# A change to a kernel

A Trainium2 kernel in raw Bass. Each change is traced through the code before it is run; then its result is given, and at the end why.

## The inputs

From the reference program:

~~~python
kernel_name = 'mk_sandwich_d1_jaxref_r4_866f90'
~~~

The reference program's inputs, by name, type and shape:

~~~text
L0_attn_hidden_states: float32 [8, 512, 512]
L0_attn_q_w: float32 [512, 512]
L0_attn_q_b: float32 [512]
L0_attn_k_w: float32 [32, 512]
L0_attn_k_b: float32 [32]
L0_attn_v_w: float32 [32, 512]
L0_attn_v_b: float32 [32]
L0_attn_o_w: float32 [512, 512]
L0_attn_o_b: float32 [512]
L0_ffn_router_weight: float32 [8, 512]
L0_ffn_gate_up_proj: float32 [8, 704, 512]
L0_ffn_down_proj: float32 [8, 512, 352]
L0_ffn_sh_gate_w: float32 [1408, 512]
L0_ffn_sh_up_w: float32 [1408, 512]
L0_ffn_sh_down_w: float32 [512, 1408]
L0_ffn_shared_gate_w: float32 [1, 512]
~~~

## The kernel

This version passes the check below. Parts that the changes do not touch are left out, as marked.

~~~python
import concourse.bass as bass
from concourse import mybir
from contextlib import ExitStack
F32 = mybir.dt.float32
F32R = mybir.dt.float32r
BF16 = mybir.dt.bfloat16
I32 = mybir.dt.int32
U32 = mybir.dt.uint32
ALU = mybir.AluOpType
ACT = mybir.ActivationFunctionType
AX_X = mybir.AxisListType.X
P = 128
S = 512
NB = 8
D = 512
C = D // P
QT = S // P
H = 16
HD = D // H
# ... lines 20 to 27 left out
TS = 512
# ... lines 29 to 32 left out
PLACE_COLUMN = [sum(PLACE_BLOCKS[:p]) for p in range(len(PLACE_WIDTH) + 1)]
# ... lines 34 to 36 left out
PLACE_OF = [*range(LOOPED), FULL, 8, FULL + 6, 9, FULL + 5, 10, FULL + 4, 11, FULL + 3, 12, FULL + 2, 13, FULL + 1, 14, 15]
# ... lines 38 to 57 left out
        self.engine, self.sem, self.n = engine, sem, 0
# ... lines 59 to 62 left out
class InverseStd:
    STEPS = 4 * NEWTON + 1
# ... lines 65 to 99 left out
    def refine(self, n):
        zero, three_halves = self.constants[:, 0, :], self.constants[:, 1, :]
        a, b, y = self.t[:, 0, :], self.t[:, 1, :], self.t[:, 2, :]
        at = self.STEPS * n
        self.nc.gpsimd.wait_ge(self.guessed, n + 1)
        def step(out, in0, in1, op):
            nonlocal at
            at += 1
            self.nc.gpsimd.tensor_tensor(out, in0, in1, op).then_inc(self.newton, 1)
            self.nc.gpsimd.wait_ge(self.newton, at)
# ... lines 110 to 117 left out
def build_attention(nc, x, wq, wvk, wo, wr, qb, vkb, ob, x1_out, xn_out, xnT_out, logits, idf, idb, mask, norm_constants):
    ctx = ExitStack()
    with ctx:
# ... lines 121 to 136 left out
        xn2 = sb("xn2", [P, QT, D])
# ... lines 138 to 142 left out
        Qs = sb("Qs", [QK + 1, H, S], F32R)
        KsS = sb("KsS", [QK, S], F32R)
        KsT = sb("KsT", [QK + 1, S], F32R)
        V = sb("V", [P, QT, HD])
        ones_f = sb("ones_f", [P, QT, HD])
# ... lines 148 to 157 left out
        bank = [ctx.enter_context(nc.psum_tensor(f"at_bank{i}", [P, 512], F32)) for i in range(8)]
        S_ps, T_ps = bank[0:3], bank[4:7]
        AV_ps, F_ps = bank[3], bank[7]
        xn2_moved = sem("xn2_moved")
        w_in, w_hi, w_split = [sem("w_in0"), sem("w_in1"), xn2_moved, sem("w_in3")], sem("w_hi"), sem("w_split")
        WEIGHTS = [(x_res[:, :, 0:2 * HD], wvk_s, wvk), (y[:], wq_s, wq), (xn2[:], wo_s, wo),
                   (x_res[:, :, 2 * HD:2 * HD + R], wr_s, wr)]
        b_in = sem("b_in")
        x_in_s, x_res_s = sem("x_in_s"), sem("x_res_s")
        q_moved = [sem(f"q_moved{c}") for c in range(C)]
        q_spilled = [sem(f"q_spilled{c}") for c in range(C)]
        kS_moved, kT_moved = sem("kS_moved"), sem("kT_moved")
        row_moved = [sem(f"row_moved{r}") for r in range(2)]
        q_dram = nc.dram_tensor("q_dram", (2, C, P, S), F32, kind="Internal").ap()
        x1_stored, xnT_stored = sem("x1_stored"), sem("xnT_stored")
        scores, rows_ps, shifted = sem("scores"), sem("rows_ps"), sem("shifted")
        summed, mixed, projected = sem("summed"), sem("mixed"), sem("projected")
        xT1_ps, qkv_ps, v_ps, xT2_ps = sem("xT1_ps"), sem("qkv_ps"), sem("v_ps"), sem("xT2_ps")
        rt_ps, lg_ps = sem("rt_ps"), sem("lg_ps")
        vk_scaled, vk_high, max_ready = sem("vk_scaled"), sem("vk_high"), sem("max_ready")
        sums_taken, inverted, spread, mixed_taken = sem("sums_taken"), sem("inverted"), sem("spread"), sem("mixed_taken")
        xT1_lo, xT2_lo, qkv_lo, v_ready, y_ready, lg_ready = (sem("xT1_lo"), sem("xT2_lo"), sem("qkv_lo"),
                                                              sem("v_ready"), sem("y_ready"), sem("lg_ready"))
        pt_ready, row_taken, OT_hi = sem("pt_ready"), sem("row_taken"), sem("OT_hi")
        xT1_hi, xT2_hi, qkv_hi, lgT_ready = sem("xT1_hi"), sem("xT2_hi"), sem("qkv_hi"), sem("lgT_ready")
        x_normed, y_normed, xn_ready = sem("x_normed"), sem("y_normed"), sem("xn_ready")
        pt_masked, OT_lo, x1_ready, made = sem("pt_masked"), sem("OT_lo"), sem("x1_ready"), sem("made")
        S_UNITS = [((2, 0), (0, (QT - 1) * P)), ((3, 0),), ((1, 0),)]
        T_UNITS = [((0, 0),), ((3, 0), (1, P)), ((2, 0),)]
        TOFF = [0, (QT + 1) * P, 2 * QT * P, QT * P]
        TFROM = [0, QT * P, 2 * QT * P]
        TW = [QT * P, QT * P, 2 * P]
# ... lines 190 to 196 stand in the diff
            return not isinstance(n, int) or 0 <= n < NB
        def group(b, s, steps):
            n = b if s >= HG + 1 else b - 1
            return (n, steps[s]) if s in steps and has(n) else (None, None)
        block = ctx.enter_context(nc.Block())
        def turns(engine, turn):
            turn(0)
            turn(1)
            with engine.Fori(2, NB - 2) as b:
                turn(b)
            for b in range(NB - 2, NB + 2):
                turn(b)
        def seq(dram, b):
            return dram[bass.ds(b, 1)].rearrange("o p t d -> p (o t) d")
        @block.sync
        def _(sp):
            sp.dma_start(x_in[:], seq(x, 0)).then_inc(x_in_s, 16)
            for part, (staged, _, dram) in enumerate(WEIGHTS[0:2]):
                sp.dma_start(staged, dram).then_inc(w_in[part], 16)
            sp.dma_start(qb_s[:], qb).then_inc(b_in, 16)
            sp.dma_start(vkb_s[:], vkb).then_inc(b_in, 16)
            sp.dma_start(ob_s[:], ob.partition_broadcast(P)).then_inc(b_in, 16)
            for part, (staged, _, dram) in enumerate(WEIGHTS[2:4]):
                sp.dma_start(staged, dram).then_inc(w_in[2 + part], 16)
            def spill_q(n, c):
                sp.wait_ge(qkv_lo, 5 * n + 2 + c)
                for half in range(2):
                    sp.dma_start(q_dram[half, c], q_h[c % 2][half][:].bitcast(F32)).then_inc(q_spilled[c], 16)
            def move_k(n, Ks, moved):
                for at, half in ((0, 0), (1, 0), (2, 1)):
                    sp.dma_start(Ks[HD * at:HD * at + HD, :].bitcast(F32),
                                  vk_h[half][HD:2 * HD, :].bitcast(F32)).then_inc(moved, 16)
            def move_q(n, c):
                if has(n - 1):
                    sp.wait_ge(shifted, 3 * (H * (n - 1) + HG * (c + 1)))
                sp.wait_ge(q_spilled[c], 32 * n + 32)
                for at, half in ((0, 0), (1, 1), (2, 0)):
                    sp.dma_start(Qs[HD * at:HD * at + HD, HG * c:HG * (c + 1), :].bitcast(F32),
# ... lines 235 to 237 left out
            sp.wait_ge(qkv_lo, 1)
            move_k(0, KsS, kS_moved)
            move_k(0, KsT, kT_moved)
            spill_q(0, 0)
            spill_q(0, 1)
            move_q(0, 0)
            move_q(0, 1)
            sp.wait_ge(w_split, 6)
            def move_row(b, s):
                n, h = head(b, s, 1)
                if has(n):
                    sp.wait_ge(row_taken, H * n + h + 1)
                    sp.dma_start(Qs[QK:QK + 1, h, :].bitcast(F32),
                                 row[:, h % 2, :].bitcast(F32)).then_inc(row_moved[h % 2], 16)
            def turn(b):
                for s in range(H):
                    if s == H - 1 and has(b + 1):
                        sp.wait_ge(scores, 3 * H * (b + 1))
                        move_k(b + 1, KsS, kS_moved)
                    move_row(b, s)
                    if s == 0 and has(b):
                        spill_q(b, 2)
                    if s == 1 and has(b):
                        move_q(b, 2)
                        spill_q(b, 3)
                    if s == 2 and has(b):
                        if has(b - 1):
# ... lines 265 to 271 stand in the diff
                                         xT[half][:].bitcast(F32)).then_inc(xnT_stored, 16)
                        sp.dma_start(seq(xn_out, b - 2), xn2[:]).then_inc(xn2_moved, 16)
                    if s == 6 and has(b - 1):
                        if has(b - 2):
                            sp.wait_ge(x1_ready, QT * (b - 1))
                        sp.dma_start(x_res[:], seq(x, b - 1)).then_inc(x_res_s, 16)
                    if s == 11 and has(b + 2):
                        sp.wait_ge(xT1_ps, C * (b + 2))
                        sp.dma_start(x_in[:], seq(x, b + 2)).then_inc(x_in_s, 16)
                    if s == 13 and has(b + 1):
                        spill_q(b + 1, 0)
                    if s == 14:
                        if has(b + 1):
                            move_q(b + 1, 0)
                            spill_q(b + 1, 1)
                        if has(b - 1):
                            sp.wait_ge(x1_ready, QT * b)
                            sp.dma_start(seq(x1_out, b - 1), y[:]).then_inc(x1_stored, 16)
                    if s == 15 and has(b + 1):
                        move_q(b + 1, 1)
            turns(sp, turn)
            sp.wait_ge(x1_stored, 16 * NB)
            sp.wait_ge(xnT_stored, 32 * NB)
            sp.wait_ge(xn2_moved, 16 * NB + 16)
        @block.tensor
        def _(pe):
# ... lines 298 to 313 left out
            def transpose_maxima(n, h):
                pe.wait_ge(max_ready, 3 * (H * n + h) + 3)
                nc.tensor.transpose(AV_ps[0:QT, 0:P], nmax[:, h % 2, :], idf[:]).then_inc(rows_ps, 1)
            def query_scores(b, s):
# ... lines 318 to 321 left out
                n, h = head(b, s, 1)
                for units in ((0,), (1, 2)):
                    for u in units:
                        if has(n):
                            pe.wait_ge(max_ready, 3 * (H * n + h) + u + 1)
# ... lines 327 to 334 left out
            def key_scores(n, h, before):
                if h == 0:
                    pe.wait_ge(kT_moved, 48 * n + 48)
                pe.wait_ge(row_moved[h % 2], 8 * H * n + 16 * (h // 2) + 16)
                for tb, tiles in enumerate(T_UNITS):
                    if has(before[0]):
                        pe.wait_ge(pt_ready, 3 * (H * before[0] + before[1]) + tb + 1)
                    for j, col in tiles:
                        w = (QT - j) * P
                        last = nc.tensor.matmul(T_ps[tb][:, col:col + w], KsT[:, j * P:(j + 1) * P], Qs[:, h, j * P:S],
                                                start=((j, col) == tiles[0]), stop=((j, col) == tiles[-1]))
                    last.then_inc(shifted, 1)
            def over_keys(weights, g, tiles):
                for j in tiles:
                    for k in range(HG):
                        last = nc.tensor.matmul(AV_ps[HD * k:HD * k + HD, j * P:S], weights[:, j, :],
                                                PT[g % 2][:, k, TOFF[j]:TOFF[j] + (QT - j) * P],
                                                start=(j == 0), stop=(j == QT - 1), tile_position=(0, HD * k))
                return last
            def begin_values(b, s):
                n, g = group(b, s, SUM_STEP)
                if g is not None:
                    pe.wait_ge(pt_masked, H * n + HG * (g + 1))
                    if g > 0:
                        pe.wait_ge(mixed_taken, C * n + g)
                    elif has(n - 1):
# ... lines 361 to 381 stand in the diff
                    if has(b):
                        pe.wait_ge(qkv_lo, 5 * b + 5)
                else:
                    pe.wait_ge(xT2_lo, C * n + c)
                transpose_x(xn2, c, F_ps, xT2_ps)
            def x_to_columns(n, c):
                if c == 0:
                    pe.wait_ge(x_normed, QT * n + QT)
                    pe.wait_ge(v_ready, n)
                    if has(n - 2):
                        pe.wait_ge(y_ready, QT * (n - 1))
                else:
                    pe.wait_ge(xT1_lo, C * n + c)
                transpose_x(x_in, c, F_ps, xT1_ps)
            def first_filler(b, s):
                if s in Q_STEP:
                    n = b if s == 0 else b + 1
# ... lines 399 to 414 stand in the diff
                    last.then_inc(lg_ps, 1)
                if 5 <= s < 5 + QT and has(b - 1):
                    i = s - 5
                    if i > 0:
                        pe.wait_ge(y_ready, QT * (b - 1) + i)
# ... lines 420 to 426 stand in the diff
                            last = nc.tensor.matmul(F_ps[:], OT[j][:, c, i * P:(i + 1) * P], wo_s[k][:, c, :],
                                                    start=(c == 0 and n == 0), stop=(c == C - 1 and n == 2))
                    last.then_inc(projected, 1)
                if s in (9, 10) and has(b + 1):
                    x_to_columns(b + 1, 2 * s - 18)
                if s == 11 and has(b + 1):
# ... lines 433 to 446 stand in the diff
                                                idf[0:HD, 0:HD], start=True, stop=True)
                    last.then_inc(v_ps, 1)
            pe.wait_ge(made, 3)
            pe.wait_ge(x_normed, QT)
            for c in range(C):
                transpose_x(x_in, c, bank[4 + c], xT1_ps)
            pe.wait_ge(xT1_lo, C)
            pe.wait_ge(w_split, 3)
            project_vk(bank[0])
            pe.wait_ge(w_split, 4)
            for c in range(C - 1):
# ... lines 458 to 485 stand in the diff
        def _(dve):
            def low_x(n, c, ps, hi_sem, lo_sem):
                dve.wait_ge(hi_sem, C * n + c + 1)
                nc.vector.tensor_tensor(xT[1][:, c, :], ps[:], xT[0][:, c, :].bitcast(F32),
                                        ALU.subtract).then_inc(lo_sem, 1)
            def low_vk(n):
                dve.wait_ge(qkv_hi, 5 * n + 1)
                if has(n - 1):
                    dve.wait_ge(kS_moved, 48 * n)
                    dve.wait_ge(kT_moved, 48 * n)
                nc.vector.tensor_copy(vk_h[0][:], vk[:]).then_inc(vk_high, 1)
                dve.wait_ge(vk_high, n + 1)
                nc.vector.tensor_tensor(vk_h[1][:], vk[:], vk_h[0][:].bitcast(F32),
                                        ALU.subtract).then_inc(qkv_lo, 1)
            def low_q(n, c, ps):
                dve.wait_ge(qkv_hi, 5 * n + c + 2)
                nc.vector.scalar_tensor_tensor(out=q_h[c % 2][1][:], in0=ps[:], scalar=qb_s[:, c:c + 1],
                                               in1=q_h[c % 2][0][:].bitcast(F32), op0=ALU.add,
                                               op1=ALU.subtract).then_inc(qkv_lo, 1)
            dve.wait_ge(x_in_s, 16)
            for i in range(QT):
                norm[0].row_stats(x_in, i)
            norm[0].await_stats(0)
            norm[0].aggregate()
# ... lines 510 to 516 left out
            dve.wait_ge(w_split, 1)
            nc.vector.tensor_tensor(vkbs_s[:], vkb_s[:], vks_s[:], ALU.mult).then_inc(w_split, 1)
            def low_weights(part):
                staged, halves, _ = WEIGHTS[part]
                dve.wait_ge(w_hi, part + 1)
                nc.vector.tensor_tensor(halves[1][:], staged, halves[0][:].bitcast(F32), ALU.subtract).then_inc(w_split, 1)
            low_weights(0)
            low_weights(1)
            for c in range(C):
                low_x(0, c, bank[4 + c], xT1_hi, xT1_lo)
            low_weights(2)
            low_weights(3)
            low_vk(0)
            for c in range(C - 1):
                low_q(0, c, bank[1 + c])
            def maximum(b, s, u):
                if not has(b):
                    return
                dve.wait_ge(scores, 3 * (H * b + s) + u + 1)
                for i, col in S_UNITS[u]:
                    last = nc.vector.tensor_reduce(nmax[:, s % 2, i:i + 1], S_ps[u][:, col:col + (i + 1) * P],
                                                   AX_X, ALU.max, negate=True)
                last.then_inc(max_ready, 1)
            def first_low(b, s):
                if s in Q_STEP:
# ... lines 542 to 550 stand in the diff
                if 5 <= s < 5 + QT and has(b - 1):
                    i = s - 5
                    if i == 0 and has(b - 2):
                        dve.wait_ge(x1_stored, 16 * (b - 1))
                        dve.wait_ge(xn_ready, QT * (b - 1))
                    dve.wait_ge(projected, QT * (b - 1) + i + 1)
                    nc.vector.tensor_tensor(y[:, i, :], F_ps[:], ob_s[:], ALU.add).then_inc(y_ready, 1)
                if s in (9, 10) and has(b + 1):
                    low_x(b + 1, 2 * s - 18, F_ps, xT1_hi, xT1_lo)
# ... lines 560 to 567 stand in the diff
                if s == 4 and has(b):
                    dve.wait_ge(v_ps, b + 1)
                    nc.vector.tensor_copy(V[:], F_ps[:, 0:QT * HD].rearrange("p (t d) -> p t d", t=QT)).then_inc(v_ready, 1)
            def take_sums(b, s):
                n, g = group(b, s, SUM_STEP)
                if g is not None:
                    dve.wait_ge(summed, C * n + g + 1)
                    nc.vector.transpose(sums_T[:], AV_ps[:]).then_inc(sums_taken, 1)
            def invert_sums(b, s):
                n, g = group(b, s - 1, SUM_STEP)
                if g is not None:
                    dve.wait_ge(sums_taken, C * n + g + 1)
                    nc.vector.reciprocal(over_T[:], sums_T[:].rearrange("p (t q) -> p t q", q=HD)[:, :, 0]
                                         ).then_inc(inverted, 1)
            def spread_inverses(b, s):
                n, g = group(b, s - 1, SUM_STEP)
                if g is not None:
                    dve.wait_ge(inverted, C * n + g + 1)
                    nc.vector.transpose(over_sum[:].rearrange("p (t q) -> p t q", q=HD),
                                        over_T[:].unsqueeze(2).to_broadcast([P, S // HD, HD])).then_inc(spread, 1)
            def scale_mixed(b, s):
                n, g = group(b, s, MIX_STEP)
                if g is not None:
                    dve.wait_ge(mixed, C * n + g + 1)
# ... lines 592 to 594 left out
                    elif has(n - 1):
                        dve.wait_ge(OT_lo, C * n)
                    nc.vector.tensor_tensor(mixed_f[:], AV_ps[:], over_sum[:], ALU.mult).then_inc(mixed_taken, 1)
            def norm_steps(b, s, at):
                x_, projection, x1_ = norm
                if has(b + 1):
                    if 1 <= s < 1 + QT and at == 3:
                        dve.wait_ge(x_in_s, 16 * (b + 2))
                        x_.row_stats(x_in, s - 1)
                    if (s, at) == (5, 0):
                        x_.await_stats(b + 1)
                    if (s, at) == (5, 1):
                        x_.aggregate()
                    if (s, at) == (5, 2):
                        x_.halve(b + 1)
                    if (s, at) == (5, 3):
                        x_.shift_bits(b + 1)
                    if (s, at) == (6, 0):
                        x_.guess(b + 1)
                if has(b - 1):
                    if 6 <= s < 6 + QT and at == 0:
                        dve.wait_ge(y_ready, QT * (b - 1) + s - 5)
                        projection.row_stats(y, s - 6)
                    if (s, at) == (9, 1):
                        projection.await_stats(b - 1)
                    if (s, at) == (9, 2):
                        projection.aggregate()
                    if (s, at) == (9, 3):
                        projection.halve(b - 1)
                    if (s, at) == (10, 0):
# ... lines 625 to 643 stand in the diff
                    maximum(b, s, 0)
                    norm_steps(b, s, 0)
                    invert_sums(b, s)
# ... lines 647 to 653 stand in the diff
                        second_low(b, s)
                    else:
                        maximum(b, s, 2)
                        norm_steps(b, s, 2)
                        first_low(b, s)
                    take_sums(b, s)
                    scale_mixed(b, s)
                    take_v(b, s)
                    norm_steps(b, s, 3)
            turns(dve, turn)
        @block.scalar
        def _(act):
            def normalize(dst, src, k, n, i, done):
                act.wait_ge(norm[k].ready, n + 1)
                nc.scalar.activation(dst[:, i, :], src[:, i, :], ACT.Identity, bias=norm[k].bias[:, i:i + 1],
                                     scale=norm[k].rstd[:, i:i + 1]).then_inc(done, 1)
            def high_x(n, c, ps, ps_sem, hi_sem):
                act.wait_ge(ps_sem, C * n + c + 1)
                nc.scalar.activation(xT[0][:, c, :], ps[:], ACT.Copy).then_inc(hi_sem, 1)
            def scale_vk(n, ps):
                act.wait_ge(qkv_ps, 5 * n + 1)
                nc.scalar.activation(vk[:], ps[0:2 * HD, :], ACT.Identity, bias=vkbs_s[:],
                                     scale=vks_s[:]).then_inc(qkv_hi, 1)
            def high_q(n, c, ps):
# ... lines 678 to 680 left out
                elif has(n - 1):
# ... lines 682 to 689 left out
            for i in range(QT):
                normalize(x_in, x_in, 0, 0, i, x_normed)
            for c in range(C):
                high_x(0, c, bank[4 + c], xT1_ps, xT1_hi)
# ... lines 694 to 700 left out
            def exponentials(b, s, tb):
                n, h = head(b, s, 3)
                if not has(n):
                    return
                g = h // HG
                act.wait_ge(shifted, 3 * (H * n + h) + tb + 1)
                if h % HG == 0 and tb == 0:
                    if g >= 2:
                        act.wait_ge(mixed, C * n + g - 1)
                    elif has(n - 1):
                        act.wait_ge(mixed, C * n + g - 1)
                nc.scalar.activation(PT[g % 2][:, h % HG, TFROM[tb]:TFROM[tb] + TW[tb]],
                                     T_ps[tb][:, 0:TW[tb]], ACT.Exp).then_inc(pt_ready, 1)
            def take_row(b, s):
                n, h = head(b, s, 1)
                if has(n):
                    act.wait_ge(rows_ps, H * n + h + 1)
                    if h >= 2:
                        act.wait_ge(row_moved[h % 2], 8 * H * n + 16 * (h // 2))
                    elif has(n - 1):
                        act.wait_ge(row_moved[h % 2], 8 * H * n)
                    nc.scalar.activation(row[:, h % 2, :], AV_ps[0:QT, 0:P], ACT.Copy).then_inc(row_taken, 1)
            def first_high(b, s):
                if s in Q_STEP:
# ... lines 725 to 735 stand in the diff
                    if s == 9 and has(b - 2):
                        act.wait_ge(xnT_stored, 32 * (b - 1))
                    high_x(b + 1, 2 * s - 18, F_ps, xT1_ps, xT1_hi)
# ... lines 739 to 746 stand in the diff
                n, g = group(b, s - 1, MIX_STEP)
                if g is not None:
                    act.wait_ge(mixed_taken, C * n + g + 1)
                    if g == 0 and has(n - 1):
                        act.wait_ge(projected, QT * n)
                    nc.scalar.activation(OT[0][:, g, :], mixed_f[:], ACT.Copy).then_inc(OT_hi, 1)
            def turn(b):
                for s in range(H):
                    exponentials(b, s, 0)
                    take_row(b, s)
                    high_mixed(b, s)
                    exponentials(b, s, 1)
                    if s in PAIRED:
                        first_high(b, s)
                        exponentials(b, s, 2)
                        second_high(b, s)
                    else:
                        exponentials(b, s, 2)
                        first_high(b, s)
                    if s in (7, 8) and has(b + 1):
                        for i in range(2 * s - 14, 2 * s - 12):
                            normalize(x_in, x_in, 0, b + 1, i, x_normed)
# ... lines 769 to 780 stand in the diff
        def _(pool):
            nc.gpsimd.memset(norm_constants[:, 0, :], 0.0)
            nc.gpsimd.memset(norm_constants[:, 1, :], 1.5)
            nc.gpsimd.memset(idf[:], 0.0)
            nc.gpsimd.memset(ones_f[:], 1.0)
            nc.gpsimd.memset(mask_f[:], 0.0).then_inc(made, 1)
            pool.wait_ge(made, 1)
            nc.gpsimd.affine_select(out=idf[:], in_=idf[:], compare_op=ALU.not_equal, fill=1.0, base=0,
                                    pattern=[[-1, P]], channel_multiplier=1)
            nc.gpsimd.affine_select(out=mask_f[:], in_=mask_f[:], compare_op=ALU.is_ge, fill=MASKED, base=0,
                                    pattern=[[-1, P]], channel_multiplier=1).then_inc(made, 1)
            pool.wait_ge(made, 2)
            for k in range(2):
                nc.gpsimd.tensor_copy(idb[:, k, :], idf[:])
                last = nc.gpsimd.tensor_copy(mask[:, k, :], mask_f[:])
            last.then_inc(made, 1)
            norm[0].refine(0)
            def mask_later_keys(b, s):
                n, h = head(b, s, 3)
                if not has(n):
                    return
                pt = PT[h // HG % 2][:, h % HG, :]
                diagonals = pt.rearrange("p (t q) -> p t q", q=P)[:, 0:2 * QT + 1:QT, :]
                exps = 3 * (H * n + h) + 3
# ... lines 805 to 809 left out
                nc.gpsimd.affine_select(out=pt[:, TOFF[1]:TOFF[1] + P], in_=pt[:, TOFF[1]:TOFF[1] + P],
                                        compare_op=ALU.is_ge, fill=0.0, base=0, pattern=[[1, P]],
                                        channel_multiplier=-1).then_inc(pt_masked, 1)
            def low_mixed(b, s):
                n, g = group(b, s - 1, MIX_STEP)
                if g is not None:
                    pool.wait_ge(OT_hi, C * n + g + 1)
                    nc.gpsimd.tensor_tensor(OT[1][:, g, :], mixed_f[:], OT[0][:, g, :].bitcast(F32),
                                            ALU.subtract).then_inc(OT_lo, 1)
            def add_residual(n, i):
                pool.wait_ge(x_res_s, 16 * n + 16)
                pool.wait_ge(y_normed, QT * n + i + 1)
                nc.gpsimd.tensor_tensor(y[:, i, :], y[:, i, :], x_res[:, i, :], ALU.add).then_inc(x1_ready, 1)
            def turn(b):
                for s in range(H):
                    if s == 6 and has(b + 1):
                        norm[0].refine(b + 1)
                    if s == 10 and has(b - 1):
                        norm[1].refine(b - 1)
                    if s == 12 and has(b - 1):
                        add_residual(b - 1, 2)
                        add_residual(b - 1, 3)
                    low_mixed(b, s)
                    mask_later_keys(b, s)
# ... lines 834 to 840 stand in the diff
    ctx = ExitStack()
    with ctx:
        def sb(name, shape, dt=F32):
            return ctx.enter_context(nc.sbuf_tensor("ro_" + name, shape, dt, align_bytes=line_of(shape, dt)))
        def sem(name):
            return ctx.enter_context(nc.semaphore("ro_" + name))
        first_place = sb("first_place", [P, E])
        expert_no = sb("expert_no", [P, E])
        place_no = sb("place_no", [P, NT])
        place_base = sb("place_base", [P, NT])
        tile_place = sb("tile_place", [P, NT])
        lane_no = sb("lane_no", [P, P])
        column_no = sb("column_no", [P, SC])
        token_no = sb("token_no", [P, NTT])
        before = sb("before", [P, P], BF16)
        ones = sb("ones", [P, P], BF16)
        top = sb("top", [P, 4, NTT])
        inv = sb("inv", [P, NTT])
        prob = sb("prob", [P, NTT, E])
        t1 = sb("t1", [P, NTT, E])
        t2 = sb("t2", [P, NTT, E])
        pick = [sb(f"pick{k}", [P, NTT, E]) for k in range(2)]
        picked = sb("picked", [P, NTT, E], BF16)
        count = [sb(f"count{k}", [P, NTT, E]) for k in range(2)]
# ... lines 865 to 1042 left out
class GatedProducts:
# ... lines 1044 to 1059 left out
    def down(self, n, c, weights, tiles=QT, tiles_before=None):
        pe, m = self.pe, self.rows[c]
        if c == 0:
            pe.wait_ge(self.s["out_taken"], QT * n if tiles_before is None else tiles_before)
# ... lines 1064 to 1077 left out
def high_x(nc, n, c, xT, gate_up_ps, s, w=TS):
    nc.scalar.wait_ge(s["xT_done"], C * n + c + 1)
    nc.scalar.activation(xT[0][:, c, 0:w], gate_up_ps[1 - c // 2][c % 2][:, 0:w], ACT.Copy).then_inc(s["xT_hi"], 1)
def low_x(nc, n, c, xT, gate_up_ps, s, w=TS):
    nc.vector.wait_ge(s["xT_hi"], C * n + c + 1)
    nc.vector.tensor_tensor(xT[1][:, c, 0:w], gate_up_ps[1 - c // 2][c % 2][:, 0:w], xT[0][:, c, 0:w].bitcast(F32),
                            ALU.subtract).then_inc(s["xT_lo"], 1)
# ... lines 1085 to 1089 left out
def gate_times_up(nc, n, c, rows, silu, act, gate_up_ps, s, w=TS, tiles_before=None):
# ... lines 1091 to 1097 left out
    else:
        nc.vector.wait_ge(s["out_done"], QT * n if tiles_before is None else tiles_before)
# ... lines 1100 to 1105 left out
class ExpertWeights:
# ... lines 1107 to 1129 left out
    def piece(self, q, r, j=None):
        which, k = self.PIECES[q]
        t = self.whole[r][which] if j is None else (self.gu_s, self.dn_s)[which][r][j]
# ... lines 1133 to 1162 left out
def build_experts(nc, xn, weights, ys, token_of_slot, stored, stage, idf):
    ctx = ExitStack()
    with ctx:
# ... lines 1166 to 1176 left out
        bank = [ctx.enter_context(nc.psum_tensor(f"ex_bank{i}", [P, 512], F32)) for i in range(8)]
# ... lines 1178 to 1191 left out
        def _(sp):
            def store(n):
                sp.wait_ge(s["out_taken"], blocks_before(n) + blocks(n))
                if isinstance(n, int):
                    at = PLACE_COLUMN[PLACE_OF[n]]
                    sp.dma_start(ys[:, at:at + BLOCKS[n], :], y_out[:, 0:BLOCKS[n], :]).then_inc(stored, 16)
                else:
                    sp.dma_start(ys[:, bass.ds(QT * n, QT), :], y_out[:]).then_inc(stored, 16)
            def turn(n, r, pair):
# ... lines 1201 to 1203 left out
                elif n == NT - 1:
# ... lines 1205 to 1269 left out
        def _(act):
            for c in range(C):
                high_x(nc, 0, c, xT, gate_up_ps, s)
            def turn(n, r, pair):
# ... lines 1274 to 1284 left out
                if not last:
                    for c in range(C):
                        high_x(nc, n + 1, c, xT, gate_up_ps, s, ahead)
# ... lines 1288 to 1293 left out
        def _(dve):
            for q in range(WN):
                weights.split_lo(0, 0, q)
            for c in range(C):
                low_x(nc, 0, c, xT, gate_up_ps, s)
            def turn(n, r, pair):
# ... lines 1300 to 1308 left out
                if not last:
                    for c in range(C):
                        low_x(nc, n + 1, c, xT, gate_up_ps, s, ahead)
            turns(dve, turn)
def build_shared(nc, stage, ys, ys_stored, x1, out, gate, weight, slot, idf, norm_constants):
    ctx = ExitStack()
    with ctx:
# ... lines 1316 to 1331 left out
        bank = [ctx.enter_context(nc.psum_tensor(f"sh_bank{i}", [P, 512], F32)) for i in range(8)]
# ... lines 1333 to 1387 left out
        def _(act):
# ... lines 1389 to 1397 left out
            def normalize(b):
                for i in range(QT):
                    act.wait_ge(norm.ready, b + 1)
                    nc.scalar.activation(f[:, i, :], f[:, i, :], ACT.Identity, bias=norm.bias[:, i:i + 1],
                                         scale=norm.rstd[:, i:i + 1]).then_inc(normed, 1)
            def turn(b, last, begun=0):
                for c in range(begun, NC):
                    gate_silu(nc, b, c, rows, silu, gate_up_ps, s)
                    if c == 6 and begun == 0:
                        normalize(b - 1)
# ... lines 1408 to 1417 left out
            normalize(NB - 1)
# ... lines 1419 to 1540 left out
~~~

## The check

Each version is built for the chip and then run in the instruction-level simulator with its race detector on. The run must end, and the outputs must be finite and agree with the reference within bounds. A version can fail by a data race, a semaphore race, a deadlock, NaN or inf, wrong values, a read of memory that it has not written, or a refusal by the build. The simulator fills memory that was never written with NaN and refuses most reads of bytes that still belong to an earlier tile.

## Change 1, to the kernel above

~~~diff
--- before.py
+++ after.py
@@ -190,7 +190,7 @@
         SUM_STEP = {9: 0, 13: 1, 1: 2, 3: 3}
         MIX_STEP = {10: 0, 14: 1, 2: 2, 4: 3}
         Q_STEP = {12: 0, 13: 1, 15: 2, 0: 3}
-        PAIRED = (1, 2, 9, 10)
+        PAIRED = (2, 3, 9, 10)
         def head(b, s, lag):
             return (b, s - lag) if s >= lag else (b - 1, s - lag + H)
         def has(n):
@@ -265,7 +265,7 @@
                             sp.wait_ge(shifted, 3 * H * b)
                             move_k(b, KsT, kT_moved)
                         move_q(b, 3)
-                    if s == 3 and has(b - 2):
+                    if s == 4 and has(b - 2):
                         sp.wait_ge(xT2_lo, C * (b - 1))
                         for half in range(2):
                             sp.dma_start(xnT_out[bass.ds(b - 2, 1), half].rearrange("o p c t -> p (o c) t"),
@@ -361,21 +361,21 @@
                         pe.wait_ge(mixed_taken, C * n)
                     if has(head(b, s, 1)[0]):
                         pe.wait_ge(row_taken, H * head(b, s, 1)[0] + head(b, s, 1)[1] + 1)
-                    over_keys(ones_f, g, range(2))
+                    over_keys(ones_f, g, range(3))
                 n, g = group(b, s, MIX_STEP)
                 if g is not None:
                     pe.wait_ge(v_ready, n + 1)
                     pe.wait_ge(sums_taken, C * n + g + 1)
                     if has(head(b, s, 1)[0]):
                         pe.wait_ge(row_taken, H * head(b, s, 1)[0] + head(b, s, 1)[1] + 1)
-                    over_keys(V, g, range(2))
+                    over_keys(V, g, range(3))
             def end_values(b, s):
                 n, g = group(b, s, SUM_STEP)
                 if g is not None:
-                    over_keys(ones_f, g, range(2, QT)).then_inc(summed, 1)
+                    over_keys(ones_f, g, range(3, QT)).then_inc(summed, 1)
                 n, g = group(b, s, MIX_STEP)
                 if g is not None:
-                    over_keys(V, g, range(2, QT)).then_inc(mixed, 1)
+                    over_keys(V, g, range(3, QT)).then_inc(mixed, 1)
             def normed_to_columns(n, b, c):
                 if c == 0:
                     pe.wait_ge(xn_ready, QT * n + QT)
@@ -399,16 +399,22 @@
                     if has(n):
                         if s == 12:
                             pe.wait_ge(qkv_hi, 5 * n + 1)
+                        elif s == 15 and has(b - 2):
+                            pe.wait_ge(lg_ready, b - 1)
                         else:
                             pe.wait_ge(qkv_lo, 5 * n + 1 + Q_STEP[s])
                         project_q(Q_STEP[s], F_ps)
-                if s in (1, 2) and has(b - 2):
-                    normed_to_columns(b - 2, b, 2 * s - 2)
-                if s == 3 and has(b - 2):
+                if s in (2, 3) and has(b - 2):
+                    normed_to_columns(b - 2, b, 2 * s - 4)
+                if s == 4 and has(b - 2):
                     pe.wait_ge(xT2_lo, C * (b - 1))
                     split_product(F_ps[0:R, :], wr_s, slice(0, R)).then_inc(rt_ps, 1)
-                if s == 4 and has(b - 2):
+                if s == 14 and has(b - 2):
                     pe.wait_ge(lgT_ready, b - 1)
+                    if has(b + 1):
+                        pe.wait_ge(qkv_lo, 5 * b + 8)
+                    elif has(b - 1):
+                        pe.wait_ge(y_ready, QT * b)
                     for t in range(QT):
                         last = nc.tensor.matmul(F_ps[:, t * R:(t + 1) * R], lgT[:, t * P:(t + 1) * P],
                                                 idf[0:R, 0:R], start=True, stop=True)
@@ -420,7 +426,7 @@
                     elif has(b):
                         pe.wait_ge(v_ready, b + 1)
                     elif has(b - 2):
-                        pe.wait_ge(lg_ready, b - 1)
+                        pe.wait_ge(lgT_ready, b - 1)
                     for c in range(C):
                         pe.wait_ge(OT_lo, C * (b - 1) + c + 1)
                         for n, (j, k) in enumerate(PASSES):
@@ -433,14 +439,14 @@
                     pe.wait_ge(xT1_lo, C * (b + 2))
                     project_vk(F_ps)
             def second_filler(b, s):
-                if s in (1, 2) and has(b - 2):
-                    normed_to_columns(b - 2, b, 2 * s - 1)
+                if s in (2, 3) and has(b - 2):
+                    normed_to_columns(b - 2, b, 2 * s - 3)
                 if s in (9, 10) and has(b + 1):
                     x_to_columns(b + 1, 2 * s - 17)
             def transpose_v(b, s):
                 if s == 4 and has(b):
                     if has(b - 2):
-                        pe.wait_ge(lg_ready, b - 1)
+                        pe.wait_ge(lgT_ready, b - 1)
                     pe.wait_ge(qkv_lo, 5 * b + 5)
                     for j in range(QT):
                         last = nc.tensor.matmul(F_ps[:, j * HD:(j + 1) * HD], vk[0:HD, j * P:(j + 1) * P],
@@ -458,28 +464,35 @@
                 project_q(c, bank[1 + c])
             pe.wait_ge(w_split, 6)
             pe.wait_ge(qkv_lo, 4)
+            def rows_of_maxima(b, s):
+                n, h = head(b, s, 1)
+                if has(n):
+                    m, g = group(b, s - 1, SUM_STEP)
+                    k, f = group(b, s - 1, MIX_STEP)
+                    if g is not None:
+                        pe.wait_ge(sums_taken, C * m + g + 1)
+                    elif f is not None:
+                        pe.wait_ge(mixed_taken, C * k + f + 1)
+                    elif has(head(b, s, 2)[0]):
+                        pe.wait_ge(row_taken, H * head(b, s, 2)[0] + head(b, s, 2)[1] + 1)
+                    transpose_maxima(n, h)
             def turn(b):
                 for s in range(H):
-                    n, h = head(b, s, 1)
-                    if has(n):
-                        m, g = group(b, s - 1, SUM_STEP)
-                        k, f = group(b, s - 1, MIX_STEP)
-                        if g is not None:
-                            pe.wait_ge(sums_taken, C * m + g + 1)
-                        elif f is not None:
-                            pe.wait_ge(mixed_taken, C * k + f + 1)
-                        elif has(head(b, s, 2)[0]):
-                            pe.wait_ge(row_taken, H * head(b, s, 2)[0] + head(b, s, 2)[1] + 1)
-                        transpose_maxima(n, h)
+                    if s == 0:
+                        first_filler(b, s)
                     if has(b):
                         query_scores(b, s)
-                    first_filler(b, s)
+                    rows_of_maxima(b, s)
+                    if s > 0:
+                        first_filler(b, s)
+                    n, h = head(b, s, 2)
+                    if s in (1, 14) and has(n):
+                        key_scores(n, h, head(b, s, 3))
                     begin_values(b, s)
                     second_filler(b, s)
                     end_values(b, s)
                     transpose_v(b, s)
-                    n, h = head(b, s, 2)
-                    if has(n):
+                    if s not in (1, 14) and has(n):
                         key_scores(n, h, head(b, s, 3))
             turns(pe, turn)
         @block.vector
@@ -542,9 +555,9 @@
                     n = b if s == 0 else b + 1
                     if has(n):
                         low_q(n, Q_STEP[s], F_ps)
-                if s in (1, 2) and has(b - 2):
-                    low_x(b - 2, 2 * s - 2, F_ps, xT2_hi, xT2_lo)
-                if s == 4 and has(b - 2):
+                if s in (2, 3) and has(b - 2):
+                    low_x(b - 2, 2 * s - 4, F_ps, xT2_hi, xT2_lo)
+                if s == 14 and has(b - 2):
                     dve.wait_ge(lg_ps, b - 1)
                     nc.vector.tensor_copy(logits[:, bass.ds(QT * (b - 2), QT), :],
                                           F_ps[:, 0:QT * R].rearrange("p (t r) -> p t r", t=QT)).then_inc(lg_ready, 1)
@@ -560,8 +573,8 @@
                 if s == 11 and has(b + 1):
                     low_vk(b + 1)
             def second_low(b, s):
-                if s in (1, 2) and has(b - 2):
-                    low_x(b - 2, 2 * s - 1, F_ps, xT2_hi, xT2_lo)
+                if s in (2, 3) and has(b - 2):
+                    low_x(b - 2, 2 * s - 3, F_ps, xT2_hi, xT2_lo)
                 if s in (9, 10) and has(b + 1):
                     low_x(b + 1, 2 * s - 17, F_ps, xT1_hi, xT1_lo)
             def take_v(b, s):
@@ -625,19 +638,19 @@
                         projection.shift_bits(b - 1)
                     if (s, at) == (10, 1):
                         projection.guess(b - 1)
-                    if s in (12, 13) and at < 2:
-                        i = 2 * (s - 12) + at
+                    if s in (12, 13) and at > 1:
+                        i = 2 * (s - 12) + at - 2
                         dve.wait_ge(x1_ready, QT * (b - 1) + i + 1)
                         x1_.row_stats(y, i)
-                    if (s, at) == (13, 2):
+                    if (s, at) == (14, 0):
                         x1_.await_stats(b - 1)
-                    if (s, at) == (13, 3):
+                    if (s, at) == (14, 1):
                         x1_.aggregate()
-                    if (s, at) == (14, 0):
+                    if (s, at) == (14, 2):
                         x1_.halve(b - 1)
-                    if (s, at) == (14, 1):
+                    if (s, at) == (14, 3):
                         x1_.shift_bits(b - 1)
-                    if (s, at) == (14, 2):
+                    if (s, at) == (15, 0):
                         x1_.guess(b - 1)
             def turn(b):
                 for s in range(H):
@@ -647,7 +660,7 @@
                     maximum(b, s, 1)
                     norm_steps(b, s, 1)
                     spread_inverses(b, s)
-                    if s in PAIRED:
+                    if s in PAIRED or s == 0:
                         first_low(b, s)
                         maximum(b, s, 2)
                         norm_steps(b, s, 2)
@@ -725,11 +738,11 @@
                     n = b if s == 0 else b + 1
                     if has(n):
                         high_q(n, Q_STEP[s], F_ps)
-                if s in (1, 2) and has(b - 2):
-                    if s == 1 and not has(b):
+                if s in (2, 3) and has(b - 2):
+                    if s == 2 and not has(b):
                         act.wait_ge(xnT_stored, 32 * (b - 2))
-                    high_x(b - 2, 2 * s - 2, F_ps, xT2_ps, xT2_hi)
-                if s == 3 and has(b - 2):
+                    high_x(b - 2, 2 * s - 4, F_ps, xT2_ps, xT2_hi)
+                if s == 4 and has(b - 2):
                     act.wait_ge(rt_ps, b - 1)
                     nc.scalar.activation(lgT[:], F_ps[0:R, :], ACT.Copy).then_inc(lgT_ready, 1)
                 if s in (9, 10) and has(b + 1):
@@ -739,8 +752,8 @@
                 if s == 11 and has(b + 1):
                     scale_vk(b + 1, F_ps)
             def second_high(b, s):
-                if s in (1, 2) and has(b - 2):
-                    high_x(b - 2, 2 * s - 1, F_ps, xT2_ps, xT2_hi)
+                if s in (2, 3) and has(b - 2):
+                    high_x(b - 2, 2 * s - 3, F_ps, xT2_ps, xT2_hi)
                 if s in (9, 10) and has(b + 1):
                     high_x(b + 1, 2 * s - 17, F_ps, xT1_ps, xT1_hi)
             def high_mixed(b, s):
@@ -769,12 +782,10 @@
                     if s in (10, 11) and has(b - 1):
                         for i in range(2 * s - 20, 2 * s - 18):
                             normalize(y, y, 1, b - 1, i, y_normed)
-                    if s == H - 1 and has(b - 1):
-                        act.wait_ge(xn2_moved, 16 * b)
-                        for i in range(2):
-                            normalize(xn2, y, 2, b - 1, i, xn_ready)
-                    if s == 0 and has(b - 2):
-                        for i in range(2, QT):
+                    if s in (0, 1) and has(b - 2):
+                        if s == 0:
+                            act.wait_ge(xn2_moved, 16 * (b - 1))
+                        for i in range(2 * s, 2 * s + 2):
                             normalize(xn2, y, 2, b - 2, i, xn_ready)
             turns(act, turn)
         @block.gpsimd
@@ -834,7 +845,7 @@
                     if s == 11 and has(b - 1):
                         add_residual(b - 1, 0)
                         add_residual(b - 1, 1)
-                    if s == 14 and has(b - 1):
+                    if s == 15 and has(b - 1):
                         norm[2].refine(b - 1)
             turns(pool, turn)
 def build_routing(nc, logits, gate, weight, slot, token_of_slot, tile_expert, weights):
~~~

### Trace

1. Hunks in order.
- `PAIRED` goes from (1, 2, 9, 10) to (2, 3, 9, 10).
- SP stores `xT` and `xn2` at s=4 instead of s=3.
- `over_keys` splits 3+1 instead of 2+2 (bank 3, `AV_ps`).
- PE: normed transposes move to s=2,3, the router product to s=4 and logits transposes to s=14 (bank 7, `F_ps`). Waits on `lg_ready`, `lgT_ready`, `qkv_lo` and `y_ready` change.
- PE turn: `query_scores` precedes the maxima rows, `first_filler` leads at s=0, and `key_scores` comes earlier at s=1 and 14.
- DVE: `low_x` moves to s=2,3 and the logits copy to s=14. x1 statistics run from (12,2) to (15,0), and `first_low` comes earlier at s=0.
- ACT: high halves move to s=2,3, `lgT` to s=4, and all `xn2` normalizing to s=0,1 of the next turn.
- Pool: `norm[2].refine` moves to s=15.

2. `F_ps` in a middle turn, b=4. s=0: `project_q(3)` waits `qkv_lo` 24, which is vk and q0 to q2 of n=4. s=2: `normed_to_columns(2,4,0)` waits `xn_ready` 12 and `qkv_lo` 25, so q3 has been read. Each later column waits for the previous one's `xT2_lo`. s=4: the router product waits `xT2_lo` 12. `transpose_v` then waits `lgT_ready` 3, meaning ACT has read the product. Projections at s=5 wait `v_ready` 5. The s=9 to 13 users keep their waits. s=14: logits wait `qkv_lo` 28 = 5·5+3, so vk, q0 and q1 of n=5 are read. s=15: `project_q(2)` waits `lg_ready` 3, incremented by the DVE copy of those logits. Every bank reuse in this turn has a wait.

3. Is the s=15 branch right when logits are absent? For b=0 and 1, `has(b-2)` is false, so `pe.wait_ge(qkv_lo, 5 * n + 1 + Q_STEP[s])` asks 5n+3, the last reader. Correct.

4. The tail. Turn 7, s=14: `has(8)` is false and `y_ready` 28 covers the projections of n=6. At s=15 there is no Q work. Turn 8, s=2: `normed_to_columns(6, 8, 0)` no longer gets the `has(b)` wait, and the bank's last reader is now the logits copy of turn 7, s=14. Does anything order that copy first? `xn_ready` 28 needs ACT's turn-8 normalizing, which needs `norm[2].ready` 7. That needs Pool's refine, which needs DVE's `guess` at (15,0), after the copy in DVE's queue. PE has also waited for `max_ready` of head (7,15) before `transpose_maxima`, and those reductions come after the copy too. The Trainium skill states that VectorE is strict FIFO and that the next op does not start until the pipe empties. The PSUM read is therefore over.

5. Turn 8 continues: s=4 product, then s=5 with `lgT_ready` 7, which is ACT's read of that product. s=14 waits `y_ready` 32. Turn 9: `xn_ready` 32 follows `guess(7)` at turn 8's (15,0). s=14 waits only `lgT_ready` 8, and no projections intervene because `has(8)` is false. Good.

6. `lgT` now lives from s=4 to s=14. The next ACT write waits `rt_ps`, raised by a PE product issued after the logits matmuls; the Trainium skill says matmuls complete in program order. Its declaration is left out, so nothing is assumed about its address.

7. `xT`: ACT's write at s=2 waits `xT2_ps`, raised after `project_q(3)` read the old contents. The s=4 store waits `xT2_lo` C·(b−1), and s=9 waits `xnT_stored` 32·(b−1). In turn 8 nothing was written at turn 7's s=9; `if s == 2 and not has(b)` waits 32·6 = 192, six stores of two DMAs. In turn 9 it waits 224. Closed.

8. `xn2`: at b=2 ACT waits `xn2_moved` 16, the weight load; at b=3 it waits 32, the load plus store 0; at b=9 it waits 128, the load plus stores 0 to 6. Store n follows `xT2_lo`, hence all of that tile's transposes. `y` is overwritten at s=5 only after `xn_ready` QT·(b−1), which now includes the normalizing at s=0,1.

9. x1 statistics: (12,2), (12,3), (13,2), (13,3) give i=0..3, each waiting `x1_ready` 4(b−1)+i+1. Pool adds rows 0,1 at s=11 and 2,3 at s=12. Await, aggregate, halve, shift and guess keep their order. Refine at s=15 waits that guess. The last is turn 8.

10. Could the s=0 order deadlock? DVE `first_low` before `maximum(b,0,2)` needs ACT `first_high`, which comes after `take_row`. That needs rows from PE, issued after `project_q(3)` and `query_scores(b,0)`. Those scores wait on the maxima of (b−1,15), already taken. No cycle. In turn 0 there are no rows or exponentials, and `project_q(3)` comes first.

11. s=1: `key_scores(b-1,15)` needs `row_moved` from SP at s=0 and `pt_ready` of head 14 from ACT at s=1. ACT's `take_row` there needs rows issued before `key_scores`. s=14: head 12 needs SP's s=13 move and the exponentials of head 11. Exponentials of head 12 wait `mixed` 4n+2 at ACT s=15, after PE's s=14 values. No cycle.

12. s=2 and 3. PE s=3 `begin_values` (sum group 3) waits `pt_masked` for head 15, masked at Pool s=2 from ACT's s=2 exponentials; those need `shifted` from PE s=1, issued. ACT's second high at s=2 needs PE's second filler, after `begin_values` for the mix of group 2, whose `sums_taken` is from DVE s=1. `mixed_taken` 4n+3 comes from DVE s=2. SP's s=4 wait sits behind these and feeds none of them.

13. PE s=14 waits q1's low half at DVE s=13, which comes after (13,2)'s `x1_ready` 4(b−1)+3. Pool s=12 provides it from `y_normed` of ACT s=11. Nothing there needs PE s=14.

14. `AV_ps`: the 3+1 split keeps `start=(j == 0)` and `stop=(j == QT - 1)`, and only bank 7 work stands between the halves. Rows carry the same waits. `nmax` parity: `maximum(b,s+1)` waits scores issued after the rows of head s−1. Safe.

15. Weighing: no missing order, cycle or wrong index was found. The riskiest new access is the turn-8 write of `F_ps` after the turn-7 logits copy, closed by `pe.wait_ge(xn_ready, QT * n + QT)` through DVE's queue order. What remains is the left-out lines. The forecast is a pass.

Verdict before the run: it passes the check (chance of passing: 85 in 100).

### Result

The version passed the check. It also gave the right result on a Trainium2 chip.

## Why change 1 passed

A near version failed with a data race:

~~~text
PsumBankConflict: PSUM bank conflict (core 0): DVE READ(at_bank7) and the earlier PE WRITE(at_bank7) both use PSUM bank 7, partitions 0-31, and nothing orders them: the earlier instruction is PE instruction #3808 and engine DVE is only synchronized with PE instructions through #3804.
Prior Instruction I-4269 :  PE Matmult out=[dt.float32@at_bank7_set+27:[[512, 128], [1, 9]]] in=[dt.float32@idf_set:[[128, 9], [1, 9]], dt.float32@at_lgT_set+384:[[512, 9], [1, 128]]] start_tensor_calc=True stop_tensor_calc=True tile_size=(32, 128) tile_position=(0, 0)  update:S[at_lg_ps]++1
[cut]
~~~

From that version to this one:

~~~diff
--- before.py
+++ after.py
@@ -414,4 +414,6 @@
                     if has(b + 1):
                         pe.wait_ge(qkv_lo, 5 * b + 8)
+                    elif has(b - 1):
+                        pe.wait_ge(y_ready, QT * b)
                     for t in range(QT):
                         last = nc.tensor.matmul(F_ps[:, t * R:(t + 1) * R], lgT[:, t * P:(t + 1) * P],
~~~

The easiest place to break is bank 7 at s == 14 in the drain turns, where the logits transposes now write `F_ps`. In turn 8, `has(9)` is false, so `pe.wait_ge(qkv_lo, 5 * b + 8)` does not apply. `lgT_ready` 7 was already awaited at s=5, so it holds nothing back. From the printed guards, PE has no query scores, values, key scores or maxima rows between the last projection at s=8 and these transposes. `pe.wait_ge(y_ready, QT * b)` asks for 32, the count raised by the DVE add that reads the last projection of n=7.

The near version lacks exactly that branch. Its message names a DVE read of `at_bank7` against PE #3808, a K=9 matmul on `at_lgT` at column 27 that raises `at_lg_ps`. That is t=3, the last of four transposes. DVE was synchronized through #3804, four earlier, which fits the last projection directly before them. The reader is therefore likely the y add of turn 8; its turn is not printed. In turn 7 the `max_ready` waits for later heads already put PE behind that add.

The message supplies the rule applied: two engines touching one bank and quadrant must be ordered. The PSUM page says the same and adds that the hardware does not arbitrate.

The trace in hindsight. The forecast was right. Step 5 decided it with "s=14 waits `y_ready` 32": this is the wait that the near version lacks, and 4·8 = 32 is correct. The step did not show that nothing else holds PE there. Step 15 named a different access as riskiest, the turn-8 write after the turn-7 logits copy.

Step 4 is false as a general statement in "the next op does not start until the pipe empties": the VectorE page adds that an op which is not held starts earlier. The recounted semaphore values in steps 2 to 9 hold.

The pass settles the order and deadlock doubts for this run. The chip result was reported separately and was right. Step 6 left `lgT`'s declaration open, and step 15 the left-out lines.

To carry over. When work on a shared PSUM bank moves to a later step, list the bank's last reader separately for the drain turns, where guards such as `has(b + 1)` remove both the usual wait and the work between, and check that a remaining wait covers that reader.
